# Splitting the row maxima into half-precision parts on GpSimd, and GpSimd's place in the shared work order

A Trainium2 kernel in raw Bass, reviewed for correctness before it was run.

## The reference

~~~python
import numpy as np
import jax
import jax.numpy as jnp
def _softmax(x, axis=-1):
    return jax.nn.softmax(x, axis=axis)
def _gelu(x):
    return jax.nn.gelu(x, approximate=True)
def _silu(x):
    return jax.nn.silu(x)
def _sigmoid(x):
    return jax.nn.sigmoid(x)
def _layernorm(x, axis=-1, eps=1e-05):
    m = jnp.mean(x, axis=axis, keepdims=True)
    v = jnp.var(x, axis=axis, keepdims=True)
    return (x - m) / jnp.sqrt(v + eps)
def _scatter_add(tgt, idx, src, axis=0):
    return tgt.at[idx].add(src)
def _segment_sum(src, seg, n):
    return jax.ops.segment_sum(src, seg, n)
kernel_name = 'mk_recurrent_d1_jaxref_r8_1856e0'
def setup_inputs(seed: int=0):
    np.random.seed(seed)
    _w = jnp.asarray
    def _L0_attn_setup():
        import math
        import jax, jax.numpy as jnp
        import numpy as np
        N_HEADS = 32
        ALIBI_BIAS_MAX = 8
        def _alibi_slopes(n_heads, alibi_bias_max=8):
            _n = 2 ** math.ceil(math.log2(n_heads))
            m = jnp.arange(1, _n + 1, dtype=jnp.float32) * (alibi_bias_max / _n)
            slopes = 1.0 / jnp.power(2.0, m)
            if _n != n_heads:
                slopes = jnp.concatenate([slopes[1::2], slopes[::2]])[:n_heads]
            return slopes
        key = jax.random.key(seed)
        k1, k2, k3 = jax.random.split(key, 3)
        B, S, D = (1, 256, 512)
        x = jax.random.normal(k1, (B, S, D), dtype=jnp.float32)
        w_qkv = jax.random.normal(k2, (3 * D, D), dtype=jnp.float32) * 0.02
        b_qkv = jnp.zeros((3 * D,), dtype=jnp.float32)
        w_out = jax.random.normal(k3, (D, D), dtype=jnp.float32) * 0.02
        b_out = jnp.zeros((D,), dtype=jnp.float32)
        return {'x': x, 'w_qkv': w_qkv, 'b_qkv': b_qkv, 'w_out': w_out, 'b_out': b_out}
    _L0_attn_in = _L0_attn_setup()
    def _L0_ffn_setup():
        import jax, jax.numpy as jnp
        import numpy as np
        _TRIPLES = [(1, 2, 3), (1, 4, 5), (1, 7, 6), (2, 4, 6), (2, 5, 7), (3, 4, 7), (3, 6, 5)]
        def _oct_struct():
            S = np.zeros((8, 8, 8), np.float32)
            S[0, 0, 0] = 1.0
            for i in range(1, 8):
                S[0, i, i] = 1.0
                S[i, 0, i] = 1.0
                S[i, i, 0] = -1.0
            for a, b, c in _TRIPLES:
                for x, y, z in ((a, b, c), (b, c, a), (c, a, b)):
                    S[x, y, z] = 1.0
                    S[y, x, z] = -1.0
            return jnp.asarray(S)
        S_OCT = _oct_struct()
        N_EMBD = 512
        HIDDEN = 1366
        def ternary_dequant(W):
            scale = jnp.mean(jnp.abs(W))
            Wq = scale * jnp.clip(jnp.round(W / scale), -1.0, 1.0)
            return W + jax.lax.stop_gradient(Wq - W)
        def oct_ternary_linear(xp, W):
            Wq = ternary_dequant(W)
            M = jnp.einsum('jik,jod->koid', S_OCT, Wq)
            return jnp.einsum('...id,koid->...ko', xp, M)
        key = jax.random.key(seed)
        k1, k2, k3, k4 = jax.random.split(key, 4)
        B, T = (2, 256)
        d8, h8 = (N_EMBD // 8, HIDDEN // 8)
        std_in = 1.0 / np.sqrt(N_EMBD)
        std_h = 1.0 / np.sqrt(HIDDEN)
        return {'x': jax.random.normal(k1, (B, T, N_EMBD), jnp.float32), 'w_gate': jax.random.normal(k2, (8, h8, d8), jnp.float32) * std_in, 'w_up': jax.random.normal(k3, (8, h8, d8), jnp.float32) * std_in, 'w_down': jax.random.normal(k4, (8, d8, h8), jnp.float32) * std_h}
    _L0_ffn_in = _L0_ffn_setup()
    _d = {'L0_attn_x': _L0_attn_in['x'], 'L0_attn_w_qkv': _L0_attn_in['w_qkv'], 'L0_attn_b_qkv': _L0_attn_in['b_qkv'], 'L0_attn_w_out': _L0_attn_in['w_out'], 'L0_attn_b_out': _L0_attn_in['b_out'], 'L0_ffn_w_gate': _L0_ffn_in['w_gate'], 'L0_ffn_w_up': _L0_ffn_in['w_up'], 'L0_ffn_w_down': _L0_ffn_in['w_down']}
    _x0 = _d['L0_attn_x']
    _d['L0_attn_x'] = jax.random.normal(jax.random.fold_in(jax.random.key(seed), 1), (2, 1024, 512), dtype=_x0.dtype)
    del _x0
    return _d
def reference(L0_attn_x, L0_attn_w_qkv, L0_attn_b_qkv, L0_attn_w_out, L0_attn_b_out, L0_ffn_w_gate, L0_ffn_w_up, L0_ffn_w_down):
    def _L0_attn_ref(x, w_qkv, b_qkv, w_out, b_out):
        import math
        import jax, jax.numpy as jnp
        import numpy as np
        N_HEADS = 32
        ALIBI_BIAS_MAX = 8
        def _alibi_slopes(n_heads, alibi_bias_max=8):
            _n = 2 ** math.ceil(math.log2(n_heads))
            m = jnp.arange(1, _n + 1, dtype=jnp.float32) * (alibi_bias_max / _n)
            slopes = 1.0 / jnp.power(2.0, m)
            if _n != n_heads:
                slopes = jnp.concatenate([slopes[1::2], slopes[::2]])[:n_heads]
            return slopes
        B, S, D = x.shape
        H = N_HEADS
        hd = D // H
        qkv = jnp.einsum('bsd,od->bso', x, w_qkv) + b_qkv
        q, k, v = jnp.split(qkv, 3, axis=-1)
        q = q.reshape(B, S, H, hd)
        k = k.reshape(B, S, H, hd)
        v = v.reshape(B, S, H, hd)
        scale = 1.0 / math.sqrt(hd)
        scores = jnp.einsum('bqhd,bkhd->bhqk', q, k) * scale
        slopes = _alibi_slopes(H, ALIBI_BIAS_MAX)
        positions = jnp.arange(1 - S, 1, dtype=jnp.float32)
        alibi = slopes[:, None] * positions[None, :]
        scores = scores + alibi[None, :, None, :]
        causal = jnp.arange(S)[:, None] >= jnp.arange(S)[None, :]
        scores = jnp.where(causal[None, None, :, :], scores, jnp.float32(-1000000000.0))
        attn = jax.nn.softmax(scores, axis=-1)
        out = jnp.einsum('bhqk,bkhd->bqhd', attn, v).reshape(B, S, D)
        return jnp.einsum('bsd,od->bso', out, w_out) + b_out
    def _L0_ffn_ref(x, w_gate, w_up, w_down):
        import jax, jax.numpy as jnp
        import numpy as np
        _TRIPLES = [(1, 2, 3), (1, 4, 5), (1, 7, 6), (2, 4, 6), (2, 5, 7), (3, 4, 7), (3, 6, 5)]
        def _oct_struct():
            S = np.zeros((8, 8, 8), np.float32)
            S[0, 0, 0] = 1.0
            for i in range(1, 8):
                S[0, i, i] = 1.0
                S[i, 0, i] = 1.0
                S[i, i, 0] = -1.0
            for a, b, c in _TRIPLES:
                for x, y, z in ((a, b, c), (b, c, a), (c, a, b)):
                    S[x, y, z] = 1.0
                    S[y, x, z] = -1.0
            return jnp.asarray(S)
        S_OCT = _oct_struct()
        N_EMBD = 512
        HIDDEN = 1366
        def ternary_dequant(W):
            scale = jnp.mean(jnp.abs(W))
            Wq = scale * jnp.clip(jnp.round(W / scale), -1.0, 1.0)
            return W + jax.lax.stop_gradient(Wq - W)
        def oct_ternary_linear(xp, W):
            Wq = ternary_dequant(W)
            M = jnp.einsum('jik,jod->koid', S_OCT, Wq)
            return jnp.einsum('...id,koid->...ko', xp, M)
        B, T, D = x.shape
        xp = x.reshape(B, T, 8, D // 8)
        gate = oct_ternary_linear(xp, w_gate).reshape(B, T, -1)
        up = oct_ternary_linear(xp, w_up).reshape(B, T, -1)
        h = jax.nn.silu(gate) * up
        hp = h.reshape(B, T, 8, h.shape[-1] // 8)
        out = oct_ternary_linear(hp, w_down).reshape(B, T, D)
        return out
    x = L0_attn_x
    xn = _layernorm(x, axis=-1)
    s = _L0_attn_ref(xn, L0_attn_w_qkv, L0_attn_b_qkv, L0_attn_w_out, L0_attn_b_out)
    g = _silu(_L0_ffn_ref(xn, L0_ffn_w_gate, L0_ffn_w_up, L0_ffn_w_down))
    x = x + s * g
    return x
_drawn_inputs = setup_inputs
def setup_inputs(seed=0):
    import zlib
    import numpy as np
    out = dict(_drawn_inputs(seed))
    spreads = {'L0_attn_b_qkv': (0.0, 0.8), 'L0_attn_b_out': (0.0, 0.8)}
    factors = {'L0_attn_w_qkv': 8.0,
     'L0_attn_w_out': 8.0,
     'L0_ffn_w_gate': 5.778,
     'L0_ffn_w_up': 5.581,
     'L0_ffn_w_down': 5.571}
    for name, (base, spread) in spreads.items():
        noise = np.random.default_rng([zlib.crc32(name.encode()), seed]).standard_normal(out[name].shape)
        drawn = base * np.exp(spread * noise) if base else spread * noise
        out[name] = jnp.asarray(drawn.astype(out[name].dtype))
    for name, factor in factors.items():
        out[name] = (out[name] * factor).astype(out[name].dtype)
    return out
~~~

## The kernel before

This version passed the check below.

Parts that the change does not touch are left out, as marked.

~~~python
import concourse.bass as bass
from concourse import mybir
from contextlib import ExitStack
B, S, D, H = 2, 1024, 512, 32
HD = D // H
T = B * S
P = 128
KT = D // P
CH = 512
NCH = T // CH
TT = CH // P
OC = 8
HO, DO = 1366 // OC, D // OC
HID = OC * HO
HT = -(-HID // P)
GRP = HO // 2
EPS = 1e-5
TRIPLES = [(1, 2, 3), (1, 4, 5), (1, 7, 6), (2, 4, 6), (2, 5, 7), (3, 4, 7), (3, 6, 5)]
QH = 4
NQ = H // QH
QUADS = B * NQ
KB = S // P
ROWS_QK = 3 * HD
ROWS_MAX = ROWS_QK + 3
ROWS_ALL = ROWS_MAX + 2
HALF = P // 2
PAIRS = QH // 2
M_SCALE = 2.0 ** 15
SLOTS = 3
INV_SCALE = 4.0
X_SCALE = 2.0 ** 8
H_SCALE = 2.0 ** -19
W_BOUND = 2.0 ** 15
W_LARGEST = 2.0 ** 14
A_SCALE = 2.0 ** -7
QK_SCALE = A_SCALE / X_SCALE
MASKED = -1.0e9 * INV_SCALE * (W_LARGEST * A_SCALE) ** 2
LOWEST = -3.0e38
EXPONENT = 0x7F800000
HALF_BIAS = 127 << 22
ROUND_UP = 1.0625
# ... lines 42 to 53 left out
OCT = octonion()
NQK = 2 * KT
TILES = NQK + TT
LN_STEPS = 4 + 4 + 1 + 4 + 4
NSIG = 3
RING = 6
NWT = 4 * KT
def hidden_rows(t):
    return min(P, HID - t * P)
def max_tiles():
# ... lines 64 to 75 left out
MRING = 3
MAXT = max_tiles()
NMAX = len(MAXT)
NITEM = NMAX + 1
ROWS_AT = 5
# ... lines 81 to 88 left out
STEPS = steps()
NST = len(STEPS)
COLS = [sum(w for _, _, w in blocks) for _, blocks in STEPS]
DIAG = [n for n, (c, blocks) in enumerate(STEPS) if blocks[0][0] >= 4 * c]
ENDS = [max(n for n, st in enumerate(STEPS) if st[0] == c) for c in range(S // CH)]
LEAD = 11
PARTS_COST = 900
LAST_PACE = 0.7
LAG = 3
PSLOTS = 5
CONSTS = 15
LATE = [t % SLOTS for t in (QUADS - 3, QUADS - 2)]
FCH = [2, 3, 0, 1]
FTILES = 2 * HT + TT
FSIG = HT + TT
FRING = 5
F_FIRST = 2 * FTILES
def position(u, i):
    if u == 0:
        at = i - (i > ROWS_AT)
        return at, at % MRING
    if u == QUADS:
        return QUADS * NITEM - 1, (QUADS * NITEM - 1) % MRING
    return u * NITEM - 1 + i, (i - 1) % MRING
def interleave(first, ahead, lead):
    main = []
    for n in range(NST):
# ... lines 116 to 119 left out
        main += [("scores", 0, (n, pair), COLS[n] + P * len(STEPS[n][1]) * (n in DIAG)) for pair in range(2)]
    items = [(1, i) for i in range(LEAD, NITEM)] if ahead else []
    items += [(2, i) for i in (range(LEAD) if lead else [ROWS_AT])] if ahead else []
    cost = [PARTS_COST if i == ROWS_AT else MAXT[i - (i > ROWS_AT)][3] * MAXT[i - (i > ROWS_AT)][5] + 64 for _, i in items]
    whole, done, out, spent = sum(m[3] for m in main) * (1 if lead else LAST_PACE), 0, [], 0
    for m in main:
        out.append(m[:3])
        done += m[3]
        while items and (spent + cost[0] / 2) * whole <= done * (sum(cost) + spent):
            spent += cost.pop(0)
            out.append(("maximum", *items.pop(0)))
    return out + [("maximum", *x) for x in items]
def work_order():
    early = [(0, i) for i in range(NITEM) if i != ROWS_AT] + [(1, i) for i in range(LEAD)]
    tiles = [(j, p) for j in range(NCH) for p in range(FTILES)]
    order, given = [], 0
    for n, tile in enumerate(tiles):
        order.append(("ffn", *tile))
        due = max(n + 1 - F_FIRST, 0) * len(early) // (len(tiles) - F_FIRST)
        order += [("maximum", *x) for x in early[given:due]]
        given = max(given, due)
    for t in range(QUADS):
        for kind, a, b in interleave(t == 0, t + 1 < QUADS, t + 2 < QUADS):
# ... lines 143 to 147 left out
ORDER = work_order()
def program(nc, x, w_qkv, b_qkv, w_out, b_out, w_gate, w_up, w_down, alibi, out):
    f32, bf16, f16, i32 = mybir.dt.float32, mybir.dt.bfloat16, mybir.dt.float16, mybir.dt.int32
    ALU, ACT, AX = mybir.AluOpType, mybir.ActivationFunctionType, mybir.AxisListType
    q_scr = nc.dram_tensor("q_scr", [B, 2, D, S], f16, kind="Internal").ap()
    k_scr = nc.dram_tensor("k_scr", [B, 2, D, S], f16, kind="Internal").ap()
    c_scr = nc.dram_tensor("c_scr", [ROWS_MAX - ROWS_QK, PAIRS, S], f16, kind="Internal").ap()
    x_scr = nc.dram_tensor("x_scr", [2, P, 2 * KT * CH], f16, kind="Internal").ap()
    v_scr = nc.dram_tensor("v_scr", [T, D], f32, kind="Internal").ap()
    g_scr = nc.dram_tensor("g_scr", [T, D], f32, kind="Internal").ap()
    o_scr = nc.dram_tensor("o_scr", [B, 2, NQ, P, CH], f32, kind="Internal").ap()
    r_scr = nc.dram_tensor("r_scr", [B, 2, NQ, QH, CH], f32, kind="Internal").ap()
    xf = x.rearrange("b s d -> (b s) d")
    outf = out.rearrange("b s d -> (b s) d")
    top = ExitStack()
    with top:
        def alloc(stack, name, shape, dt):
            return stack.enter_context(nc.sbuf_tensor(name, shape, dt))
        def sem(name):
            return top.enter_context(nc.semaphore(name))
        psum = top.enter_context(nc.psum_tensor("psum", [P, 8, CH], f32))
        banks = [psum[:, i, :] for i in range(8)]
        identf = alloc(top, "identf", [P, P], f32)
        identb = alloc(top, "identb", [P, P], bf16)
        ident16 = alloc(top, "ident16", [P, P], f16)
        causal = alloc(top, "causal", [P, 2, P], bf16)
        unit = alloc(top, "unit", [P, 2, P], bf16)
        ahead = alloc(top, "ahead", [P, CH], bf16)
        ones = alloc(top, "ones", [P, P], f32)
        primer = alloc(top, "primer", [P, 16], f32)
        wscale = alloc(top, "wscale", [P, 4], f32)
        exp_scale = alloc(top, "exp_scale", [P, 1], f32)
        out_scale = alloc(top, "out_scale", [P, 1], f32)
        gate_half = alloc(top, "gate_half", [P, 1], f32)
        down_half = alloc(top, "down_half", [P, 1], f32)
        OW = alloc(top, "OW", [P, 2, KT, D], f16)
        X16 = [alloc(top, f"X16{i}", [P, 2, KT, CH], f16) for i in range(2)]
        QKs = [alloc(top, f"QKs{i}", [P, 2, PAIRS, S], f16) for i in range(SLOTS)]
        Qs, Ks = ([x[:, i] for x in QKs] for i in range(2))
        Vs = [alloc(top, f"Vs{i}", [P, KB, 2 * QH * HD], f32) for i in range(SLOTS)]
        mx = [alloc(top, f"mx{i}", [P, 2, PAIRS, KB], f32) for i in range(2)]
        mx2 = [alloc(top, f"mx2{i}", [P, 2, PAIRS, KB // 2], f32) for i in range(2)]
        mshown = [alloc(top, f"mshown{i}", [P, CH], bf16) for i in range(2)]
        mparts = alloc(top, "mparts", [P, 3, 2, PAIRS * KB], f16)
        mrows = alloc(top, "mrows", [2 * QH * KB, P], f16)
        osum = [alloc(top, f"osum{i}", [P, CH], f32) for i in range(2)]
        N_MG, N_MD, N_HH = KT * 2 * HID // 2, HT * D // 2, HT * CH // 2
        room = alloc(top, "room", [P, N_MG + N_MD + (NSIG + 2) * CH + 2 * N_HH], f32)
        at = [0]
        def take(n):
            at[0] += n
            return room[:, at[0] - n:at[0]]
        MG = take(N_MG).bitcast(f16).rearrange("p (t w h) -> p t w h", t=KT, w=2)
        MD = take(N_MD).bitcast(f16).rearrange("p (t d) -> p t d", t=HT)
        hid = [take(CH) for i in range(NSIG)]
        g_stage = [take(CH) for i in range(2)]
        shared = take(2 * N_HH)
        HHs = shared[:, 0:N_HH].bitcast(f16).rearrange("p (t n) -> p t n", t=HT)
        HLs = shared[:, N_HH:].bitcast(f16).rearrange("p (t n) -> p t n", t=HT)
        NG, ND = 2 * 2 * OC * DO, OC * HO
        GN = shared[0:GRP, 0:NG].rearrange("p (w g j d) -> p w g j d", w=2, g=2, j=OC)
        DN = shared[:, NG:NG + ND].rearrange("p (j d) -> p j d", j=OC)
        gtern = shared[0:GRP, NG + ND:NG + ND + NG // 2].bitcast(bf16).rearrange("p (w g j d) -> p w g j d", w=2, g=2, j=OC)
        dtern = shared[:, NG + ND + NG // 2:NG + ND + NG // 2 + ND // 2].bitcast(bf16).rearrange("p (j d) -> p j d", j=OC)
        wroom = room[:, 0:2 * KT * D]
        one = ExitStack()
        W16 = alloc(one, "W16", [P, 2, KT, 3 * D], f16)
        xin = alloc(one, "xin", [P, TT, D], f32)
        wnat = alloc(one, "wnat", [P, 2 * KT * D], f32)
        wslot = [(wnat, wroom)[i // 2][:, i % 2 * KT * D:(i % 2 + 1) * KT * D].rearrange("p (t d) -> p t d", t=KT) for i in range(4)]
        NMDN = OC // 2 * ND
# ... lines 219 to 244 left out
        rounded = alloc(one, "rounded", [P, 2], f32)
        c_rows = alloc(one, "c_rows", [P, (ROWS_MAX - ROWS_QK) * PAIRS * S // P], f16)
        asum = alloc(one, "asum", [P, 3], f32)
        mean = alloc(one, "mean", [P, 3], f32)
# ... lines 249 to 253 left out
        two = ExitStack()
        top.enter_context(two)
        probs = [alloc(two, f"probs{i}", [P, QH, CH], f32) for i in range(PSLOTS)]
        sums_room = [alloc(two, f"sums_room{i}", [P, KT, CH], f32) for i in range(2)]
# ... lines 258 to 261 left out
        AA = [[chunk_view(room[:, (2 * i + r) * N_TILE:(2 * i + r + 1) * N_TILE].bitcast(f16)) for i in range(2)] for r, N_TILE in ((0, KT * CH // 2), (1, KT * CH // 2))]
        AH, AL = AA
# ... lines 264 to 302 left out
        mg_done = sem("mg_done")
        mdn_act = sem("mdn_act")
        mdn_dve = sem("mdn_dve")
        mdt_done = sem("mdt_done")
        md_done = sem("md_done")
        tile_done = sem("tile_done")
        evac_done = sem("evac_done")
        q1_done = sem("q1_done")
        q3_done = sem("q3_done")
        qk_stored = [sem(f"qk_stored{i}") for i in range(2)]
        v_stored = [sem(f"v_stored{i}") for i in range(2)]
        f_filled = sem("f_filled")
        f_sig = sem("f_sig")
        f_evac = sem("f_evac")
        hh_done = sem("hh_done")
        hl_done = sem("hl_done")
        x_back = [sem(f"x_back{i}") for i in range(2)]
        g_stored = [sem(f"g_stored{i}") for i in range(2)]
        q_ones = sem("q_ones")
        v_ones = sem("v_ones")
        stacked = [sem(f"stacked{i}") for i in range(SLOTS)]
        max_filled = sem("max_filled")
        max_read = sem("max_read")
        max_step = sem("max_step")
        m_stacked = sem("m_stacked")
        parts_filled = sem("parts_filled")
        s_filled = sem("s_filled")
        exp_done = sem("exp_done")
        pv_done = sem("pv_done")
        o_copied = sem("o_copied")
        o_stored = [sem(f"o_stored{i}") for i in range(2)]
        bo_loaded = sem("bo_loaded")
        den_loaded = sem("den_loaded")
        den_done = sem("den_done")
        rec_stored = sem("rec_stored")
        num_loaded = [sem(f"num_loaded{i}") for i in range(NCH)]
        rec_loaded = [sem(f"rec_loaded{i}") for i in range(2)]
        tok_loaded = [sem(f"tok_loaded{i}") for i in range(NCH)]
        att_done = sem("att_done")
        ah_done = sem("ah_done")
        al_done = sem("al_done")
        proj_done = sem("proj_done")
        proj_read = sem("proj_read")
        gated_done = sem("gated_done")
        fin_done = sem("fin_done")
        last_done = sem("last_done")
        fin_stored = sem("fin_stored")
        NTT = 4
        ACT_DOWN = 6
        NLOAD = 2 * (2 * 3 + 1) + 1
        MSTEP = 3
        LN_AT = [2, 3, 4, 5, 6]
        ROOT_AT = 4
# ... lines 356 to 365 left out
        SIDES = [(xl_done, kt + 1) for kt in range(KT)] + [(scale_ready, 3)] + [(wl_done, n + 1) for n in range(2 * KT, 3 * KT)]
# ... lines 367 to 369 left out
        SIDE_X = [0, 9, 19, 27]
        SIDE_SUM = {2: 4, 3: 13}
        SIDE_W = {n: (5 if n < 3 * KT else 14 - KT) + n - 2 * KT for n in range(2 * KT, NWT)}
        SIDE_MEAN, SIDE_TERN, SIDE_DOWN = 18, 23, 31
# ... lines 374 to 378 left out
        def stack_uses(t):
            return (t // SLOTS + 1) * NLOAD * 16
        block = top.enter_context(nc.Block())
        @block.sync
        def _(sp):
# ... lines 384 to 395 left out
            def load(t):
# ... lines 397 to 413 left out
                sp.dma_start(Vs[s][:, :, 0:QH * HD], v_scr[b * S:(b + 1) * S, hq * (QH * HD):(hq + 1) * (QH * HD)].rearrange("(k p) c -> p k c", p=P)
                             ).then_inc(stacked[s], 16)
            def maximum(t):
                sp.wait_ge(max_read, position(t + 1, ROWS_AT)[0] + 1 + MRING)
                for u in range(2):
                    sp.dma_start(Qs[t % SLOTS][u * HALF + ROWS_MAX:u * HALF + ROWS_ALL], mrows[u * QH * KB:(u + 1) * QH * KB]).then_inc(m_stacked, 16)
            def store(t, c):
                sp.wait_ge(o_copied, t * 2 + c + 1)
# ... lines 422 to 514 left out
            residuals(0)
            for w in ORDER[late_quad:last_quad]:
                beside(w)
            sp.wait_ge(s_filled, (QUADS - 1) * (2 * NST))
# ... lines 519 to 551 left out
            sp.wait_ge(fin_stored, NCH * TT * 16)
        @block.gpsimd
        def _(pool):
            nc.gpsimd.memset(identf[:], 0.0).then_inc(s_const, 1)
            nc.gpsimd.memset(identb[:], 0.0).then_inc(s_const, 1)
            nc.gpsimd.memset(ident16[:], 0.0).then_inc(s_const, 1)
            nc.gpsimd.memset(causal[:], 0.0).then_inc(s_const, 1)
            nc.gpsimd.memset(unit[:], 0.0).then_inc(s_const, 1)
            nc.gpsimd.memset(ones[:], 1.0).then_inc(s_const, 1)
            nc.gpsimd.memset(ahead[:], 0.0).then_inc(s_const, 1)
            pool.wait_ge(s_const, 7)
            nc.gpsimd.affine_select(out=identf[:], in_=identf[:], compare_op=ALU.not_equal, fill=1.0, base=0,
                                    pattern=[[-1, P]], channel_multiplier=1).then_inc(s_const, 1)
            nc.gpsimd.affine_select(out=identb[:], in_=identb[:], compare_op=ALU.not_equal, fill=1.0, base=0,
                                    pattern=[[-1, P]], channel_multiplier=1).then_inc(s_const, 1)
            nc.gpsimd.affine_select(out=ident16[:], in_=ident16[:], compare_op=ALU.not_equal, fill=1.0, base=0,
                                    pattern=[[-1, P]], channel_multiplier=1).then_inc(s_const, 1)
            pool.dma_start(b_col[:], b_qkv.rearrange("(t p) -> p t", p=P), allow_slow_non_contiguous=True).then_inc(bias_loaded, 16)
            pool.dma_start(bv_row[:], b_qkv[2 * D:3 * D].partition_broadcast(P)).then_inc(bias_loaded, 16)
            for u in range(2):
                rows = slice(u * HALF, (u + 1) * HALF)
                pool.wait_ge(s_const, 10 + 2 * u)
                nc.gpsimd.affine_select(out=causal[rows], in_=causal[rows], compare_op=ALU.is_ge, fill=MASKED, base=0,
                                        pattern=[[HALF, 2], [-1, P]], channel_multiplier=1).then_inc(s_const, 1)
                pool.wait_ge(s_const, 11 + 2 * u)
                nc.gpsimd.affine_select(out=unit[rows], in_=unit[rows], compare_op=ALU.not_equal, fill=1.0, base=0,
                                        pattern=[[HALF, 2], [-1, P]], channel_multiplier=1).then_inc(s_const, 1)
            pool.wait_ge(s_const, 14)
            nc.gpsimd.affine_select(out=ahead[:], in_=ahead[:], compare_op=ALU.is_ge, fill=MASKED, base=CH - P,
                                    pattern=[[-1, CH]], channel_multiplier=1).then_inc(s_const, 1)
            primed = [(q3_done, 2), (exp_done, 2), (max_read, MRING), (pv_done, PSLOTS), (m_stacked, 32), (o_stored[0], 16), (o_stored[1], 16)]
            primed += [(x, 16) for x in qk_stored + v_stored]
            for n, (ring, count) in enumerate(primed):
                nc.gpsimd.memset(primer[:, n:n + 1], 0.0).then_inc(ring, count)
            nc.gpsimd.memset(mparts[:, 2], 0.0).then_inc(parts_filled, 1)
            for i in range(SLOTS):
                nc.gpsimd.memset(Vs[i][:, :, QH * HD:], 1.0).then_inc(v_ones, 1)
            for c in range(NCH):
                for m in range(NQK):
                    pool.wait_ge(evac_done, c * TILES + m + 1)
                    nc.gpsimd.tensor_tensor(qk_stage[m % 2][:, 1, :], rest[m % 2][:], qk_stage[m % 2][:, 0, :], ALU.subtract).then_inc(q3_done, 1)
            for j in range(NCH):
                for t in range(HT):
                    n = hidden_rows(t)
                    pool.wait_ge(hh_done, j * HT + t + 1)
                    nc.gpsimd.tensor_tensor(HLs[0:n, t, :], hid[t % NSIG][0:n], HHs[0:n, t, :], ALU.subtract).then_inc(hl_done, 1)
            for c in range(NCH - 1):
                for t in range(TT):
                    pool.wait_ge(gated_done, c * TT + t + 1)
                    nc.gpsimd.tensor_tensor(xres[c][t], gate[c][:, t, :], xres[c][t], ALU.add).then_inc(fin_done, 1)
        @block.scalar
        def _(act):
            def root_of(c):
                act.wait_ge(ln_step, c * LN_STEPS + 9)
                nc.scalar.activation(std[:], var_eps[:], ACT.Sqrt).then_inc(std_done, 1)
            def split_x(c, kt):
                if c >= 2 and kt == 0:
                    act.wait_ge(x_kept[c % 2], 16)
                act.wait_ge(xt_done, c * KT + kt + 1)
                nc.scalar.activation(X16[c % 2][:, 0, kt, :], banks[(SIDE_X[c] + kt) % 2], ACT.Identity, scale=X_SCALE).then_inc(xh_done, 1)
            def high_weight(n):
                og, kt, hi, _ = weight(n)
                act.wait_ge(scale_ready, og + 1)
                act.wait_ge(wt_done, n + 1)
                src = wt_bank(n) if n < 2 * KT else banks[SIDE_W[n] % 2]
                nc.scalar.activation(hi, src, ACT.Identity, scale=wscale[:, og:og + 1]).then_inc(wh_done, 1)
            def squares(og):
                act.wait_ge(w_loaded[og], 16)
                nc.scalar.activation(dump[og], wslot[og].rearrange("p t d -> p (t d)"), ACT.Square, accum_out=wsum[:, 3 + og:4 + og]).then_inc(squared, 1)
            def copy_ternary(n):
# ... lines 622 to 631 left out
            def copy_down(m):
                rows = hidden_rows(m)
                act.wait_ge(mdt_done, m + 1)
                nc.scalar.activation(MD[0:rows, m, :], banks[(SIDE_DOWN + m) % 2][0:rows].bitcast(bf16)[:, 0:D], ACT.Identity).then_inc(md_done, 1)
# ... lines 636 to 702 left out
            def tangent(j, p):
# ... lines 704 to 711 left out
                if j * FSIG + t >= NSIG:
                    if t < NSIG:
                        act.wait_ge(f_evac, j * FTILES - NSIG + t + 1)
                    elif t < HT + NSIG:
                        act.wait_ge(hl_done, j * HT + t - NSIG + 1)
                    else:
                        act.wait_ge(f_evac, tile - NSIG + 1)
                nc.scalar.activation(hid[t % NSIG][0:n], f_bank(tile)[0:n], ACT.Tanh, scale=scale[0:n, 0:1]).then_inc(f_sig, 1)
            def high(j, t):
                n = hidden_rows(t)
                act.wait_ge(f_evac, j * FTILES + 2 * t + 2)
                nc.scalar.activation(HHs[0:n, t, :], hid[t % NSIG][0:n], ACT.Identity).then_inc(hh_done, 1)
            def high_attention(c):
                if c >= 2:
# ... lines 726 to 752 left out
        def _(dve):
# ... lines 754 to 759 left out
            def normalise_x(c, stage):
# ... lines 761 to 772 left out
                if stage == 2:
                    dve.wait_ge(ln_step, base + 8)
                    nc.vector.tensor_scalar(var_eps[:], moments[:, :, 1], EPS, None, ALU.add).then_inc(ln_step, 1)
                if stage == 3:
                    dve.wait_ge(std_done, c + 1)
# ... lines 778 to 786 left out
                if stage == 4:
                    dve.wait_ge(ln_step, base + 13)
                    for t in range(TT):
                        nc.vector.tensor_scalar(xin[:, t, :], xin[:, t, :], moments[:, t, 0:1], rstd[:, t:t + 1],
                                                ALU.subtract, ALU.mult).then_inc(ln_step, 1)
            def split_x(c, kt):
                dve.wait_ge(xh_done, c * KT + kt + 1)
                nc.vector.scalar_tensor_tensor(out=X16[c % 2][:, 1, kt, :], in0=banks[(SIDE_X[c] + kt) % 2], scalar=X_SCALE, in1=X16[c % 2][:, 0, kt, :],
                                               op0=ALU.mult, op1=ALU.subtract).then_inc(xl_done, 1)
            def low_weight(n):
                og, kt, hi, lo = weight(n)
                dve.wait_ge(wh_done, n + 1)
                src = wt_bank(n) if n < 2 * KT else banks[SIDE_W[n] % 2]
                nc.vector.scalar_tensor_tensor(out=lo, in0=src, scalar=wscale[:, og:og + 1], in1=hi, op0=ALU.mult, op1=ALU.subtract).then_inc(wl_done, 1)
            def scale_of(og):
                dve.wait_ge(sum_done, og + 1)
# ... lines 803 to 807 left out
                link(nc.vector.tensor_scalar(biased[:, one].bitcast(i32), halved[:, one].bitcast(i32), HALF_BIAS, None, ALU.add), scale_step, scaled)
                nc.vector.tensor_scalar(wscale[:, one].bitcast(i32), biased[:, one].bitcast(i32), EXPONENT, None, ALU.bitwise_and).then_inc(scale_ready, 1)
            def inverse_of(n, factor, out, signal):
                one = slice(n, n + 1)
                link(nc.vector.reciprocal(inverse[:, one], both[:, one]), scale_step, scaled)
                link(nc.vector.tensor_scalar(rounded[:, one], inverse[:, one], ROUND_UP * factor, None, ALU.mult), scale_step, scaled)
                nc.vector.tensor_scalar(out[:].bitcast(i32), rounded[:, one].bitcast(i32), EXPONENT, None, ALU.bitwise_and).then_inc(*signal)
            def query_key_scales():
                for i in range(2):
# ... lines 817 to 822 left out
                link(nc.vector.tensor_tensor(both[:, 0:1], rounded[:, 1:2], wscale[:, 1:2], ALU.mult), scale_step, scaled)
                nc.vector.tensor_scalar(c_rows[:], ones[:, 0:c_rows.shape[-1]], both[:, 0:1], None, ALU.mult).then_inc(c_ready, 1)
                inverse_of(0, 1.0 / INV_SCALE, exp_scale, (c_ready, 1))
            def value_scales():
# ... lines 827 to 836 left out
            def ffn_scales():
                dve.wait_ge(mean_ready, 1)
                nc.vector.tensor_scalar(mean[:], banks[SIDE_MEAN % 2][:, 0:3], 1.0 / (OC * HO * DO), None, ALU.mult).then_inc(mean_read, 1)
                dve.wait_ge(mean_read, 1)
                nc.vector.tensor_scalar(half[:], mean[:], 0.5, None, ALU.mult)
                nc.vector.tensor_scalar(gate_half[:], mean[:, 0:1], 0.5 / X_SCALE, None, ALU.mult)
                link(nc.vector.tensor_tensor(gu_scale[:], mean[:, 0:1], mean[:, 1:2], ALU.mult), mean_step, meant)
                nc.vector.tensor_scalar(down_half[:], gu_scale[:], mean[:, 2:3], 0.5 / (X_SCALE * X_SCALE * H_SCALE), ALU.mult, ALU.mult).then_inc(mean_read, 1)
                link(nc.vector.tensor_scalar(nhalf[:], mean[:], -0.5, None, ALU.mult), mean_step, meant)
            def ternary_gate_up(w):
                if w:
                    dve.wait_ge(tern_gu, w)
                link(nc.vector.tensor_scalar(gneg, GN[:, w].rearrange("p g j d -> p (g j d)"), nhalf[0:GRP, w:w + 1], None, ALU.is_lt), mean_step, meant)
                nc.vector.scalar_tensor_tensor(out=gtern[:, w].rearrange("p g j d -> p (g j d)"),
                                               in0=GN[:, w].rearrange("p g j d -> p (g j d)"), scalar=half[0:GRP, w:w + 1], in1=gneg,
                                               op0=ALU.is_gt, op1=ALU.subtract).then_inc(tern_gu, 1)
            def ternary_down():
                link(nc.vector.tensor_scalar(dneg, DN, nhalf[:, 2:3], None, ALU.is_lt), mean_step, meant)
                nc.vector.scalar_tensor_tensor(out=dtern, in0=DN, scalar=half[:, 2:3], in1=dneg,
                                               op0=ALU.is_gt, op1=ALU.subtract).then_inc(tern_dn, 1)
                dve.wait_ge(tern_dn, 1)
            def place_gate_up(k):
                for i in range(OC):
                    j, sign = OCT[k][i]
                    rows = slice(DO * (i % 2), DO * (i % 2 + 1))
                    last = nc.vector.tensor_scalar(MG[rows, i // 2, :, k * HO:(k + 1) * HO], TTs[rows, :, j, :], sign, None, ALU.mult)
                last.then_inc(mg_done, 1)
            def place_down(i):
                for k in range(OC):
                    j, sign = OCT[k][i]
                    rows = slice(DO * (k % 2), DO * (k % 2 + 1))
                    nc.vector.tensor_scalar(MDn[rows, k // 2, i, :], dtern[rows, j, :], sign, None, ALU.mult).then_inc(mdn_dve, 1)
            def third(c, m):
                dve.wait_ge(q1_done, c * NQK + m + 1)
# ... lines 871 to 899 left out
                        low_weight((2 + c) * KT + m - 2 + c)
                    if c == 1 and m == 6:
                        ffn_scales()
                    if c == 2 and m == 0:
                        ternary_down()
                    if c == 2 and m in (1, 2):
                        place_down(OC - 3 + m)
                    if c == 2 and m == NTT + 1:
                        dve.wait_ge(tt_copied, NTT)
                    if c == 2 and m > NTT:
                        place_gate_up(m - NTT - 1)
                    if c == 3 and m < OC - 3:
                        place_gate_up(3 + m)
                    if c + 1 < NCH and m in LN_AT:
                        normalise_x(c + 1, LN_AT.index(m))
                for t in range(TT):
                    values(c, t)
                    if c + 1 < NCH:
                        split_x(c + 1, t)
                    if c == 1 and t < 2:
                        ternary_gate_up(t)
            def read_max(t, i):
                at, bank = position(t, i)
                s = t % 2
                dve.wait_ge(max_filled, at + 1)
                if i == ROWS_AT:
                    dve.wait_ge(m_stacked, t * 32)
                    nc.vector.tensor_copy(mrows[:], m_bank[bank][0:2 * QH * KB, 0:P // 2].bitcast(f16)).then_inc(max_read, 1)
                    return
                qb, u, pair, n, k0, keys = max_tile(i)
                dst = mx[s][:, u, pair:pair + n, qb:qb + 1] if k0 == 0 else mx2[s][:, u, pair:pair + n, qb - 4:qb - 3]
                if n == 1 and masked_tile(qb, k0, keys):
                    dve.wait_ge(s_const, CONSTS)
                    dve.wait_ge(max_read, at - 1 + MRING)
                    nc.vector.tensor_tensor_reduce(out=mshown[at % 2][:, 0:keys], in0=m_bank[bank][:, 0:keys], in1=ahead[:, CH - keys:], scale=1.0,
                                                   scalar=LOWEST, op0=ALU.add, op1=ALU.max, accum_out=dst.rearrange("p h q -> p (h q)")
                                                   ).then_inc(max_read, 1)
                    return
                nc.vector.tensor_reduce(dst, m_bank[bank][:, 0:n * keys].rearrange("p (n k) -> p n k", n=n), AX.X, ALU.max
                                        ).then_inc(max_read, 1)
            def parts(t):
                s = t % 2
                dve.wait_ge(max_read, position(t, NITEM - 1)[0] + 1 + MRING)
                back = mx[s][:].rearrange("p u h q -> p (u h) q")[:, :, 4:8]
                nc.vector.tensor_tensor(back, back, mx2[s][:].rearrange("p u h q -> p (u h) q"), ALU.max).then_inc(max_step, 1)
                found = mx[s][:].rearrange("p u h q -> p u (h q)")
                high, low = (mparts[:, 0:2, r, :] for r in range(2))
                dve.wait_ge(max_step, t * MSTEP + 1)
                nc.vector.tensor_scalar(high, found, -1.0 / M_SCALE, None, ALU.mult).then_inc(max_step, 1)
                dve.wait_ge(max_step, t * MSTEP + 2)
                nc.vector.scalar_tensor_tensor(out=low, in0=found, scalar=-1.0 / M_SCALE, in1=high, op0=ALU.mult,
                                               op1=ALU.subtract).then_inc(max_step, 1)
            def gated(j, p):
                tile = j * FTILES + p
                t = p // 2 if p < 2 * HT else HT + p - 2 * HT
                n = hidden_rows(t) if t < HT else P
                held = hid[t % NSIG][0:n]
                if p < 2 * HT and p % 2:
                    dve.wait_ge(f_filled, tile + 1)
                    dve.wait_ge(f_evac, tile)
                    nc.vector.scalar_tensor_tensor(out=held, in0=f_bank(tile)[0:n], scalar=H_SCALE / 2, in1=held, op0=ALU.mult, op1=ALU.mult).then_inc(f_evac, 1)
                    return
                dve.wait_ge(f_sig, j * FSIG + t + 1)
                if t < HT:
                    nc.vector.scalar_tensor_tensor(out=held, in0=held, scalar=1.0, in1=f_bank(tile)[0:n], op0=ALU.add, op1=ALU.mult).then_inc(f_evac, 1)
                    return
                d = j * TT + t - HT
                if d >= 2:
                    dve.wait_ge(g_stored[d % 2], d // 2 * 16)
                nc.vector.scalar_tensor_tensor(out=g_stage[d % 2], in0=held, scalar=1.0, in1=f_bank(tile), op0=ALU.add, op1=ALU.mult).then_inc(f_evac, 1)
            for w in ORDER:
                if w[0] == "maximum":
                    read_max(w[1], w[2])
                    if w[2] == NITEM - 1:
                        parts(w[1])
                if w[0] == "ffn":
                    gated(w[1], w[2])
            def invert(c):
                dve.wait_ge(den_loaded, max(c + 1, 2) * 16)
                nc.vector.reciprocal(den[:, c, :], den[:, c, :]).then_inc(den_done, 1)
            def normalise(c):
                dve.wait_ge(num_loaded[c], KT * 16)
                dve.wait_ge(rec_loaded[c % 2], (c // 2 + 1) * KT * 16)
                for kt in range(KT):
                    nc.vector.tensor_tensor(num[c][:, kt, :], num[c][:, kt, :], rec[c % 2][:, kt, :], ALU.mult).then_inc(att_done, 1)
            def low(c):
                if c >= 2:
                    dve.wait_ge(proj_done, (c - 1) * TT)
                for kt in range(KT):
                    dve.wait_ge(ah_done, c * KT + kt + 1)
                    nc.vector.scalar_tensor_tensor(out=AL[c % 2][:, kt, :], in0=num[c][:, kt, :], scalar=QK_SCALE, in1=AH[c % 2][:, kt, :],
                                                   op0=ALU.mult, op1=ALU.subtract).then_inc(al_done, 1)
            def finish(c):
                dve.wait_ge(tok_loaded[c], (1 + TT // 2) * 16)
# ... lines 994 to 1009 left out
            normalise(0)
            low(0)
            normalise(1)
            invert(2)
            low(1)
            invert(3)
            for c in range(2):
                dve.wait_ge(o_stored[c], QUADS * 16 + 16)
            for c in range(NCH):
                finish(c)
                if c + 2 < NCH:
                    normalise(c + 2)
                    low(c + 2)
        @block.tensor
        def _(pe):
# ... lines 1025 to 1145 left out
            def fill_max(t, i):
                at, bank = position(t, i)
                s = t % SLOTS
                if i == 0:
# ... lines 1150 to 1152 left out
                    pe.wait_ge(stacked[s], stack_uses(t))
                pe.wait_ge(max_read, at + 1)
                if i == ROWS_AT:
                    if t == 1:
                        pe.wait_ge(parts_filled, 1)
                    pe.wait_ge(max_step, t * MSTEP)
                    nc.tensor.transpose(m_bank[bank][0:3 * QH * KB, 0:P // 2].bitcast(f16), mparts[:].rearrange("p u r n -> p (u r n)"), ident16[:]
                                        ).then_inc(max_filled, 1)
# ... lines 1161 to 1195 left out
            def products(t, n):
# ... lines 1197 to 1207 left out
                last.then_inc(pv_done, 1)
            def ffn(j, p):
                tile = j * FTILES + p
                bank = f_bank(tile)
# ... lines 1212 to 1228 left out
                else:
# ... lines 1230 to 1233 left out
                    for k in range(HT):
                        n = hidden_rows(k)
                        if t == 0:
                            pe.wait_ge(hl_done, j * HT + k + 1)
                        nc.tensor.matmul(bank, HHs[0:n, k, tok], MD[0:n, k, :], start=(k == 0), stop=False)
                        last = nc.tensor.matmul(bank, HLs[0:n, k, tok], MD[0:n, k, :], start=False, stop=(k == HT - 1))
# ... lines 1240 to 1249 left out
            for c in range(NCH):
                if c == 1:
                    pe.wait_ge(o_copied, 2 * QUADS)
                    pe.wait_ge(max_read, position(QUADS, ROWS_AT)[0] + 1 + MRING)
                pe.wait_ge(al_done, c * KT + KT)
                high, low = AH[c % 2], AL[c % 2]
# ... lines 1256 to 1275 left out
_INS = ["L0_attn_x", "L0_attn_w_qkv", "L0_attn_b_qkv", "L0_attn_w_out", "L0_attn_b_out", "L0_ffn_w_gate", "L0_ffn_w_up", "L0_ffn_w_down"]
def kernel(**inputs):
# ... lines 1278 to 1282 left out
    args = [nc.dram_tensor(n, a.shape, mybir.dt.from_np(a.dtype), kind="ExternalInput").ap() for n, a in arrays.items()]
    arrays["alibi"] = alibi_parts()
    alibi = nc.dram_tensor("alibi", arrays["alibi"].shape, mybir.dt.float16, kind="ExternalInput").ap()
    out = nc.dram_tensor("out", (B, S, D), mybir.dt.float32, kind="ExternalOutput").ap()
# ... lines 1287 to 1290 left out
~~~

## The change

The change takes load off VectorE by moving the scaling and high/low float16 split of each quad's row maxima to GpSimd. VectorE keeps only the final merge of the two key halves and signals it on a new semaphore, `max_whole`. GpSimd scales into a new fp32 buffer `mscaled`, copies it to the high half, and subtracts to get the low half. GpSimd now walks `ORDER`, so that the first quad's part of this work falls between its residual computations for the hidden layer.

~~~diff
--- before.py
+++ after.py
@@ -187,8 +187,9 @@
         Vs = [alloc(top, f"Vs{i}", [P, KB, 2 * QH * HD], f32) for i in range(SLOTS)]
         mx = [alloc(top, f"mx{i}", [P, 2, PAIRS, KB], f32) for i in range(2)]
         mx2 = [alloc(top, f"mx2{i}", [P, 2, PAIRS, KB // 2], f32) for i in range(2)]
         mshown = [alloc(top, f"mshown{i}", [P, CH], bf16) for i in range(2)]
+        mscaled = alloc(top, "mscaled", [P, 2, PAIRS * KB], f32)
         mparts = alloc(top, "mparts", [P, 3, 2, PAIRS * KB], f16)
         mrows = alloc(top, "mrows", [2 * QH * KB, P], f16)
         osum = [alloc(top, f"osum{i}", [P, CH], f32) for i in range(2)]
         N_MG, N_MD, N_HH = KT * 2 * HID // 2, HT * D // 2, HT * CH // 2
@@ -323,8 +324,9 @@
         stacked = [sem(f"stacked{i}") for i in range(SLOTS)]
         max_filled = sem("max_filled")
         max_read = sem("max_read")
         max_step = sem("max_step")
+        max_whole = sem("max_whole")
         m_stacked = sem("m_stacked")
         parts_filled = sem("parts_filled")
         s_filled = sem("s_filled")
         exp_done = sem("exp_done")
@@ -589,13 +591,28 @@
             for c in range(NCH):
                 for m in range(NQK):
                     pool.wait_ge(evac_done, c * TILES + m + 1)
                     nc.gpsimd.tensor_tensor(qk_stage[m % 2][:, 1, :], rest[m % 2][:], qk_stage[m % 2][:, 0, :], ALU.subtract).then_inc(q3_done, 1)
-            for j in range(NCH):
-                for t in range(HT):
-                    n = hidden_rows(t)
-                    pool.wait_ge(hh_done, j * HT + t + 1)
-                    nc.gpsimd.tensor_tensor(HLs[0:n, t, :], hid[t % NSIG][0:n], HHs[0:n, t, :], ALU.subtract).then_inc(hl_done, 1)
+            def low_hidden(j, t):
+                n = hidden_rows(t)
+                pool.wait_ge(hh_done, j * HT + t + 1)
+                nc.gpsimd.tensor_tensor(HLs[0:n, t, :], hid[t % NSIG][0:n], HHs[0:n, t, :], ALU.subtract).then_inc(hl_done, 1)
+            def parts(t):
+                found = mx[t % 2][:].rearrange("p u h q -> p u (h q)")
+                high, low = (mparts[:, 0:2, r, :] for r in range(2))
+                pool.wait_ge(max_whole, t + 1)
+                nc.gpsimd.tensor_scalar(mscaled[:], found, -1.0 / M_SCALE, None, ALU.mult).then_inc(max_step, 1)
+                if t > 0:
+                    pool.wait_ge(max_read, position(t, ROWS_AT)[0] + 1 + MRING)
+                pool.wait_ge(max_step, t * MSTEP + 1)
+                nc.gpsimd.tensor_copy(high, mscaled[:]).then_inc(max_step, 1)
+                pool.wait_ge(max_step, t * MSTEP + 2)
+                nc.gpsimd.tensor_tensor(low, mscaled[:], high, ALU.subtract).then_inc(max_step, 1)
+            for w in ORDER:
+                if w[0] == "ffn" and 0 < w[2] <= 2 * HT and w[2] % 2 == 0:
+                    low_hidden(w[1], w[2] // 2 - 1)
+                if w[0] == "maximum" and w[2] == NITEM - 1:
+                    parts(w[1])
             for c in range(NCH - 1):
                 for t in range(TT):
                     pool.wait_ge(gated_done, c * TT + t + 1)
                     nc.gpsimd.tensor_tensor(xres[c][t], gate[c][:, t, :], xres[c][t], ALU.add).then_inc(fin_done, 1)
@@ -920,8 +937,10 @@
                         ternary_gate_up(t)
             def read_max(t, i):
                 at, bank = position(t, i)
                 s = t % 2
+                if i == 0 and t >= 2:
+                    dve.wait_ge(max_step, (t - 1) * MSTEP)
                 dve.wait_ge(max_filled, at + 1)
                 if i == ROWS_AT:
                     dve.wait_ge(m_stacked, t * 32)
                     nc.vector.tensor_copy(mrows[:], m_bank[bank][0:2 * QH * KB, 0:P // 2].bitcast(f16)).then_inc(max_read, 1)
@@ -940,16 +959,9 @@
             def parts(t):
                 s = t % 2
                 dve.wait_ge(max_read, position(t, NITEM - 1)[0] + 1 + MRING)
                 back = mx[s][:].rearrange("p u h q -> p (u h) q")[:, :, 4:8]
-                nc.vector.tensor_tensor(back, back, mx2[s][:].rearrange("p u h q -> p (u h) q"), ALU.max).then_inc(max_step, 1)
-                found = mx[s][:].rearrange("p u h q -> p u (h q)")
-                high, low = (mparts[:, 0:2, r, :] for r in range(2))
-                dve.wait_ge(max_step, t * MSTEP + 1)
-                nc.vector.tensor_scalar(high, found, -1.0 / M_SCALE, None, ALU.mult).then_inc(max_step, 1)
-                dve.wait_ge(max_step, t * MSTEP + 2)
-                nc.vector.scalar_tensor_tensor(out=low, in0=found, scalar=-1.0 / M_SCALE, in1=high, op0=ALU.mult,
-                                               op1=ALU.subtract).then_inc(max_step, 1)
+                nc.vector.tensor_tensor(back, back, mx2[s][:].rearrange("p u h q -> p (u h) q"), ALU.max).then_inc(max_whole, 1)
             def gated(j, p):
                 tile = j * FTILES + p
                 t = p // 2 if p < 2 * HT else HT + p - 2 * HT
                 n = hidden_rows(t) if t < HT else P
~~~

## The check

The check is the build for the chip, then a run in the instruction-level simulator with its race detector on. The run must end, and the outputs must be finite and agree with the reference within bounds. The ways it can end:

A. it passes
B. a data race: two accesses to the same memory (SBUF, PSUM or DRAM) that nothing orders, a PSUM bank conflict among them
C. a semaphore race: a wait that different increments can meet, or an increment or clear that is not ordered with a wait and can change what the wait sees
D. deadlock or hang: instructions wait on each other for ever, whether the build finds the cycle, the simulator stops, or the run times out
E. NaN or inf turns up in an output or on the way
F. wrong values: finite, but they differ from the reference by more than the check allows
G. a read of memory that was never written or still holds another tile's data, or an access out of bounds
H. the build refuses the kernel: no space, an operand or instruction that the hardware rules do not allow, or a check of the builder such as low-precision accumulation
I. the chip stops the program with an error

## The review, before the run

**`mx` (VectorE writes, GpSimd reads).** VectorE waits for `max_read` of item `NITEM - 1`, so every reduction of quad t has landed. It then merges and increments `max_whole`. GpSimd waits `max_whole >= t + 1` before reading `found`.

The slot is written again by quad t+2. There `dve.wait_ge(max_step, (t - 1) * MSTEP)` means 3(t'+1) for t' = t-2, which is all three steps of the earlier quad. `mx2` and the in-place `back` write are covered too, because those steps follow `max_whole`. Quads t and t+1 use different slots.

**`mparts` (GpSimd writes, TensorE reads).** The transpose at (t, `ROWS_AT`) waits `max_step >= t * MSTEP`, so it sees the complete split of t-1. Before overwriting `high`, GpSimd waits for `max_read` at `position(t, ROWS_AT)[0] + 1 + MRING`. VectorE gives that only after `max_filled` for the transpose. For t = 0 there is no such item, and the code skips the wait. `mparts[:, 2]` is a separate range, guarded by `parts_filled`.

**`mscaled`, one copy only.** This is the least trustworthy place, since the first instruction of `parts(t)` overwrites it with no direct wait on the previous `low`. The order is indirect. `max_whole >= t + 1` follows VectorE's read of (t, `ROWS_AT`), which follows TensorE's transpose, which waited for `max_step >= 3t`. The previous subtraction is the increment that reaches 3t, so the reuse is ordered, t = 1 included (`max_step >= 3`).

Within one quad, waits for 3t+1 and 3t+2 stand between scale, copy and subtract. GpSimd therefore does not rely on program order through SBUF.

**Counts.** `max_step` has only GpSimd incrementing it, three per quad; 16 quads give 48, which is what item (`QUADS`, `ROWS_AT`) needs. `max_whole` has only VectorE, one per quad. Both engines use the same test, `w[2] == NITEM - 1`; the extra (`QUADS`, `ROWS_AT`) item does not meet it.

**Hidden-layer residuals.** HT = 11, so p = 2, 4, ..., 22 gives t = 0..10, which is 11 calls per chunk and 44 in all, in the old order. `hl_done` keeps its numbering.

**Deadlock.** GpSimd can now block on either stream, so the order matters.
- `low_hidden(j, t)` stands at p = 2t+2, after VectorE's p = 2t+1.
- TensorE's first down tile, p = 22, needs all 11 residuals, and the last is issued at that same entry, before any later `parts`.
- The latest `tangent` wait on `hl_done` for a chunk is at p = 24 and needs t = 10, issued at p = 22.
- `parts(t)` needs only maximum items at or before its own entry. Its consumer, (t+1, 5), comes six items later.
- VectorE's new wait at (t, 0) needs `parts(t-2)`, long past.

ScalarE's main loop is not shown. If its `high(t)` ran far behind the order, GpSimd could hold back `parts(0)`. But TensorE's p = 22 already forces all eleven to be prompt.

**VectorE waits removed.** The old in-function waits on `max_step` ordered only the split itself. `mshown` and `mrows` have their own waits.

**Shapes and rules.** `found`, `mscaled` and `high` are all [128, 2, 16]. No PSUM operand reaches GpSimd. An fp32-minus-f16 subtract writing an f16 half already appears in the `HLs` residual. `mscaled` costs 128 bytes per partition; total SBUF use cannot be summed from the shown code, so a small risk remains.

**Numerics.** `M_SCALE` is 2^15, so scaling in fp32 is exact barring underflow. `high` is the same rounding as before and `low` the same difference.

Chances: A 90%, B 3%, C 1%, D 2%, E 0.5%, F 1%, G 0.5%, H 2%, I 0%.
Forecast: A

## The result

The version passed the check. It also gave the right result on a Trainium2 chip.

## An earlier try

An earlier version of this change deadlocked:

~~~text
DeadlockException: Deadlock detected!
simulate(): machine quiescent with 31 timeline(s) still parked — deadlock:
  core 0 I-1595: parked on SemWait { wait: SyncWait { sync_type: semaphore, id: 155, ant_name: Some("f_evac"), wait_mode: sem_ge_imm, wait_value: Some(100), wait_reg: None }, receive_overhead_ns: 8 }
  core 0 I-1597: parked on DeviceAcquire { device: Engine { engine: Activation, component: WAIT_STAGE }, role: OTHER, parts: DeviceParts { mask: 65535, mode: 0 } }
  core 0 I-264: parked on SemWait { wait: SyncWait { sync_type: semaphore, id: 168, ant_name: Some("max_read"), wait_mode: sem_ge_imm, wait_value: Some(50), wait_reg: None }, receive_overhead_ns: 0 }
  core 0 I-3567: parked on SemWait { wait: SyncWait { sync_type: semaphore, id: 167, ant_name: Some("max_filled"), wait_mode: sem_ge_imm, wait_value: Some(47), wait_reg: None }, receive_overhead_ns: 11 }
  core 0 I-7782: parked on DeviceAcquire { device: Engine { engine: PE, component: WAIT_STAGE }, role: OTHER, parts: DeviceParts { mask: 65535, mode: 0 } }
[cut]
~~~

From that version to this one:

~~~diff
--- before.py
+++ after.py
@@ -586,34 +586,38 @@
             for n, (ring, count) in enumerate(primed):
                 nc.gpsimd.memset(primer[:, n:n + 1], 0.0).then_inc(ring, count)
             nc.gpsimd.memset(mparts[:, 2], 0.0).then_inc(parts_filled, 1)
             for i in range(SLOTS):
                 nc.gpsimd.memset(Vs[i][:, :, QH * HD:], 1.0).then_inc(v_ones, 1)
             for c in range(NCH):
                 for m in range(NQK):
                     pool.wait_ge(evac_done, c * TILES + m + 1)
                     nc.gpsimd.tensor_tensor(qk_stage[m % 2][:, 1, :], rest[m % 2][:], qk_stage[m % 2][:, 0, :], ALU.subtract).then_inc(q3_done, 1)
-            for j in range(NCH):
-                for t in range(HT):
-                    n = hidden_rows(t)
-                    pool.wait_ge(hh_done, j * HT + t + 1)
-                    nc.gpsimd.tensor_tensor(HLs[0:n, t, :], hid[t % NSIG][0:n], HHs[0:n, t, :], ALU.subtract).then_inc(hl_done, 1)
-            for t in range(QUADS):
+            def low_hidden(j, t):
+                n = hidden_rows(t)
+                pool.wait_ge(hh_done, j * HT + t + 1)
+                nc.gpsimd.tensor_tensor(HLs[0:n, t, :], hid[t % NSIG][0:n], HHs[0:n, t, :], ALU.subtract).then_inc(hl_done, 1)
+            def parts(t):
                 found = mx[t % 2][:].rearrange("p u h q -> p u (h q)")
                 high, low = (mparts[:, 0:2, r, :] for r in range(2))
                 pool.wait_ge(max_whole, t + 1)
                 nc.gpsimd.tensor_scalar(mscaled[:], found, -1.0 / M_SCALE, None, ALU.mult).then_inc(max_step, 1)
                 if t > 0:
                     pool.wait_ge(max_read, position(t, ROWS_AT)[0] + 1 + MRING)
                 pool.wait_ge(max_step, t * MSTEP + 1)
                 nc.gpsimd.tensor_copy(high, mscaled[:]).then_inc(max_step, 1)
                 pool.wait_ge(max_step, t * MSTEP + 2)
                 nc.gpsimd.tensor_tensor(low, mscaled[:], high, ALU.subtract).then_inc(max_step, 1)
+            for w in ORDER:
+                if w[0] == "ffn" and 0 < w[2] <= 2 * HT and w[2] % 2 == 0:
+                    low_hidden(w[1], w[2] // 2 - 1)
+                if w[0] == "maximum" and w[2] == NITEM - 1:
+                    parts(w[1])
             for c in range(NCH - 1):
                 for t in range(TT):
                     pool.wait_ge(gated_done, c * TT + t + 1)
                     nc.gpsimd.tensor_tensor(xres[c][t], gate[c][:, t, :], xres[c][t], ALU.add).then_inc(fin_done, 1)
         @block.scalar
         def _(act):
             def root_of(c):
                 act.wait_ge(ln_step, c * LN_STEPS + 9)
                 nc.scalar.activation(std[:], var_eps[:], ACT.Sqrt).then_inc(std_done, 1)
~~~

## Which parts matter

Each of these was run through the same check:

- the change without its part at lines 593 to 597 (from `for j in range(NCH):`) of the kernel before: deadlocked ("DeadlockException: Deadlock detected! / simulate(): machine quiescent with 38 timeline(s) still parked — deadlock: /   core 0 I-1484: parked on SemWait { wait: SyncWait { sync_type: semaphore, id: 155, ant_name: Some("f_evac"), wait_mode: sem_ge_imm, wait_value: Some(100), wait_reg: None }, receive_overhead_ns: 8 }")
- the change without its part at lines 944 to 951 (from `nc.vector.tensor_tensor(back, back, mx2[s][:].rearrange("p u h q -> p `) of the kernel before: deadlocked ("DeadlockException: Deadlock detected! / simulate(): machine quiescent with 52 timeline(s) still parked — deadlock: /   core 0 I-1591: parked on SemWait { wait: SyncWait { sync_type: semaphore, id: 157, ant_name: Some("hl_done"), wait_mode: sem_ge_imm, wait_value: Some(41), wait_reg: None }, receive_overhead_ns: 8 }")

## Why

The fragile point is where GpSimd does `parts(0)`. TensorE's transpose at (1, `ROWS_AT`) waits `max_step >= t * MSTEP`, which is 3 for t = 1. `work_order` puts that item among the FFN tiles, because `early` takes (1, i) for i below `LEAD` = 11 and `ROWS_AT` is 5.

The earlier try ran every residual on GpSimd first and every `parts` afterwards. Its parked waits locate the stall:
- `f_evac` at 100 fits `high(3, 10)`: 3·26 + 2·10 + 2. The increment to 100 comes from `gated(3, 21)`, tile 99.
- `max_filled` at 47 is VectorE's `at + 1` for item 46.
- `max_read` at 50 fits the sync engine's `position(1, ROWS_AT)[0] + 1 + MRING` with the same item 46.

`NITEM` is not printed, but item 46 = `NITEM - 1 + 5` gives 42. Then `early` holds 41 + 11 = 52 items, spread over 52 tiles, one after each. Item (1, 5), index 46 of that list, falls after tile 98 and before tile 99. All three parked values agree with this.

The cycle, as the parked waits and the printed code suggest (the main loops of TensorE and ScalarE are left out, and TensorE's own wait is not among the printed lines):
- TensorE stands at (1, 5) and waits for `parts(0)`; its fill of tile 99 comes later.
- VectorE stands at `read_max(1, 5)`; its `gated(3, 21)` comes later.
- ScalarE stands at `high(3, 10)` and waits for that `gated`.
- GpSimd's `parts(0)` comes after `low_hidden(3, 10)`, which waits for `hh_done` from `high(3, 10)`.

The final version walks `ORDER`. With the same count, `parts(0)` falls after tile 92, which is p = 14 of chunk 3. That is after `low_hidden(3, 6)`, before `low_hidden(3, 7)`, and before (1, 5). `low_hidden(j, t)` stands at p = 2t + 2, one FFN tile after the `gated` that `high(j, t)` waits for.

The two partial runs confirm the layout:
- Without the GpSimd part, nothing increments `max_step`. A printed wait is again `f_evac` at 100.
- Without the VectorE part, nothing increments `max_whole`, so GpSimd stops at `parts(0)`. The printed wait is `hl_done` at 41. Forty increments is exactly `low_hidden` through (3, 6), and 41 is what `tangent` needs for hidden tile 10 of chunk 3.

The remaining places hold by the code:
- `mx` slot reuse: VectorE waits `max_step >= (t - 1) * MSTEP` before (t, 0), so `parts(t - 2)` is complete. VectorE's earlier read of (t - 1, `ROWS_AT`) already follows a transpose that waited for the same count, so by the code this wait looks redundant (its removal was not run).
- `mscaled` has one copy. `max_whole >= t + 1` follows VectorE's read of (t, `ROWS_AT`), which follows the transpose, which waited for `max_step >= 3t`. The last subtraction of quad t-1 gives that value.
- `mparts`: for t > 0, GpSimd waits for `max_read` past (t, `ROWS_AT`) before writing `high`.
- `max_step`: three increments per quad, all on GpSimd, so 48 over 16 quads, which the item (`QUADS`, `ROWS_AT`) needs.
- Numbers: the factor 2^-15 is a power of two, so scaling into fp32 changes no mantissa bits barring underflow. `high` and `low` then come from the same value as before.

Not settled: whether each new wait is needed on its own, since none was removed singly, and whether the move saves time.

## On a chip

The Trainium skill's "GPSIMD Engine Reference" says consecutive Pool instructions are not a barrier between its cores. Here the first step of `parts` reads what VectorE wrote, behind `max_whole`; each later step reads partitions that its own core wrote, and `max_step` waits stand between the steps by the code. The chip run gave the right result.

## The review in hindsight

The forecast was right, and the deadlock section decided it: "`low_hidden(j, t)` stands at p = 2t+2" and "`parts(t)` needs only maximum items at or before its own entry". The earlier try failed on exactly this order.

Two supporting steps are weak. "TensorE's p = 22 already forces all eleven to be prompt" does not close the ScalarE doubt, because in chunk 3 that tile comes after item (1, 5) in the inferred order. `high`'s own wait is met by `gated` at p = 2t + 1, but where ScalarE issues `high` is not printed. The earlier try gives the evidence: ScalarE had reached `high(3, 10)` although `parts(0)` had not run.

"Comes six items later" fails for the last quad: with `lead` false the list is `[ROWS_AT]`, so the consumer is the very next maximum item. The order still holds there.

The review named `mscaled` as least trustworthy; the runs show that the place of `parts` in GpSimd's stream was the fragile point.

## What to carry to other kernels

When work moves to another engine, place it in that engine's stream relative to every other job there, not only against its own data. An in-order engine that finishes one loop before starting the next can hold back a result that the first loop's producers need. If the other engines interleave two streams through a shared order, walk the same order on the new engine and check that each job's inputs come from entries at or before its own, with no cycle within an entry. Check which engines increment each moved semaphore, and that every waiter's count still matches those increments.
